# A change to a kernel

A Trainium2 kernel in raw Bass. Each change is traced through the code before it is run; then its result is given, and at the end why.

## The inputs

The reference program's inputs, by name, type and shape:

~~~text
x: float32 [4, 256, 256]
fside_BxSxS_0: float32 [4, 256, 256]
cond_512: float32 [4, 64]
L0_cond_w: float32 [256]
L0_cond_u: float32 [256]
L0_attn_W: float32 [256, 256]
L0_attn_g1: float32 [16]
L0_attn_g2: float32 [16]
L0_attn_g3: float32 [16]
L0_cond2_w: float32 [256]
L0_cond2_u: float32 [256]
L0_ffn_weight: bfloat16 [256, 256]
L0_ffn_bias: bfloat16 [256]
L1_cond_w: float32 [256]
L1_cond_u: float32 [256]
L1_attn_w_q: float32 [256, 256]
L1_attn_w_k: float32 [256, 256]
L1_attn_w_v: float32 [256, 256]
L1_attn_w_o: float32 [256, 256]
L1_cond2_w: float32 [256]
L1_cond2_u: float32 [256]
L1_ffn_w1: float32 [1024, 256]
L1_ffn_w2: float32 [256, 1024]
~~~

## The kernel

This version passes the check below. Parts that the changes do not touch are left out, as marked.

~~~python
from contextlib import ExitStack
import numpy as np
import concourse.bass as bass
from concourse import mybir
ALU = mybir.AluOpType
ACT = mybir.ActivationFunctionType
AX = mybir.AxisListType.X
F32 = mybir.dt.float32
BF16 = mybir.dt.bfloat16
FP8 = mybir.dt.float8e4
P = 128
B, T, C = 4, 256, 256
HALF = C // P
TT = T // P
SEG = HALF * T
N = B * SEG
H, D = 16, 16
SLOT = 32
CH = 4
PAIRS = H // 2
LAYERS = 4
HID = 4 * C
EXP30 = float(np.exp(np.float32(30.0)))
ROUND = 12582912.0
EPS_RMS = float(np.finfo(np.float32).eps)
EPS_Q8 = 1e-6
EPS_BIT = 1e-5
BLOCKED = -1e30
QSCALE = float(D) ** -0.5
# ... lines 30 to 46 stand in the diff
]
def build(nc, xT_d, kT_d, vec_d, cond_d, gains_d, gcol_d, attn0_d, ffn0_d, bias0_d, attn1_d, w1_d, w2_d,
          ident_d, rope_d, out_d):
    ctx = ExitStack()
    with ctx:
        def sb(name, shape, dt=F32):
            return ctx.enter_context(nc.sbuf_tensor(name, shape, dt))
        S = {n: ctx.enter_context(nc.semaphore(n)) for n in LOADS + STEPS}
        xT = sb("xT", [P, N])
        kT = sb("kT", [P, N])
        sg = sb("sg", [P, N])
        ek = sb("ek", [P, N])
        vf = sb("vf", [P, N])
        ekv = sb("ekv", [P, N])
        G = [sb(f"G{l}", [P, N]) for l in range(LAYERS)]
        EU = [sb(f"EU{i}", [P, N]) for i in range(2)]
        DT = [sb(f"DT{i}", [P, N + 8]) for i in range(2)]
        RING = 2
        mv = sb("mv", [P, RING, SEG])
        nf = sb("nf", [P, RING, SEG])
        nb = sb("nb", [P, RING, SEG])
        df = sb("df", [P, RING, SEG])
        db = sb("db", [P, RING, SEG])
        vec = sb("vec", [P, 2, LAYERS, HALF])
        cond = sb("cond", [P, B, 64])
        csum = sb("csum", [P, B])
        cth = sb("cth", [P, B])
        fb = sb("fb", [P, B])
        dtf = sb("dtf", [P, B])
        ew = sb("ew", [P, LAYERS, HALF])
        dw = sb("dw", [P, LAYERS, HALF])
        dec = sb("dec", [P, LAYERS, B, HALF])
        ident = sb("ident", [P, P])
        identb = sb("identb", [P, P], BF16)
        ones = sb("ones", [P, P])
        gains = sb("gains", [P, 3, D])
        gg = sb("gg", [P, D])
# ... lines 84 to 89 stand in the diff
        w8 = sb("w8", [P, HALF, C], BF16)
        w8q = sb("w8q", [P, HALF, C], FP8)
        bias8 = sb("bias8", [P, HALF], BF16)
        rope = sb("rope", [P, TT, 2, D])
# ... lines 94 to 112 stand in the diff
        qTb = [bfv[:, 0], bfv[:, 1]]
        kTb = [bfv[:, 2], bfv[:, 3]]
        rot1 = [nf[:, i, :].rearrange("p (h d) -> p h d", d=D) for i in range(2)]
# ... lines 116 to 134 left out
        PM = ctx.enter_context(nc.psum_tensor("PM", [P, 2, 512], F32))
        PO = ctx.enter_context(nc.psum_tensor("PO", [P, 2, 512], F32))
        def seg(b, lo=0, n=SEG):
            return slice(b * SEG + lo, b * SEG + lo + n)
# ... lines 139 to 146 left out
        def vt_col(buf, row):
# ... lines 148 to 155 stand in the diff
        def _(sp):
            for b in range(B):
                sp.dma_start(kT[:, seg(b)], kT_d[:, seg(b)]).then_inc(S[f"ld_k{b}"], 16)
                if b == 0:
                    sp.dma_start(cond[:], cond_d.partition_broadcast(P)).then_inc(S["ld_cond"], 16)
# ... lines 161 to 182 left out
        def _(pool):
            count = [0]
            def link(ins):
# ... lines 186 to 256 stand in the diff
            link(nc.gpsimd.memset(kp[half[0], :, kq, D + 1:D + 2], 1.0))
            link(nc.gpsimd.memset(kp[half[1], :, kq, D + 1:D + 2], 0.0))
            for p in SLOTS1:
                b, j = p // PAIRS + 2, p % PAIRS
                if j == 1 and b < B:
# ... lines 262 to 264 left out
                    for u in range(TT):
                        pool.wait_ge(S["rope_done"], TT * b + u + 1)
                        for n, rows in enumerate((kq, kk)):
                            dst = kp[:, b % 2, rows, :][:, u * H:(u + 1) * H, 0:D]
# ... lines 269 to 275 stand in the diff
                    nc.gpsimd.tensor_copy(kTb[b % 2], kT1[b % 3][:]).then_inc(S["kTb_done"], 1)
        @block.scalar
        def _(act):
# ... lines 279 to 291 left out
            def eu(l):
                if l >= 2:
                    act.wait_ge(S["den_ready"], B * (l - 1))
                for h in range(HALF):
                    nc.scalar.activation(halves(EU[l % 2])[:, :, h, :], halves(kT)[:, :, h, :], ACT.Exp,
                                         bias=vec[:, 1, l, h:h + 1]).then_inc(S["eu_done"], 1)
# ... lines 298 to 306 stand in the diff
                if b == 0:
                    act.wait_ge(S["ld_vec"], 16)
                    nc.scalar.activation(ew[:], vec[:, 0], ACT.Exp).then_inc(S["decay_exp"], 1)
                    act.wait_ge(S["decay_exp"], 1)
# ... lines 311 to 328 stand in the diff
                act.wait_ge(S["pads_set"], 4)
                nc.scalar.activation(rs[:], ss[:], ACT.Ln, scale=1.0 / D, bias=epsc[:]).then_inc(S["rs0_done"], 1)
                act.wait_ge(S["rs0_done"], 2 * b + 1)
                nc.scalar.activation(rs[:], rs[:], ACT.Exp, scale=-0.5).then_inc(S["rs0_done"], 1)
            def kT_copy(b):
                act.wait_ge(S["ktr0_done"], b + 1)
                if b >= 2:
# ... lines 336 to 347 stand in the diff
            kT_copy(0)
            act.wait_ge(S["gains_done"], 1)
            for p in range(SLOTS0):
                b, j = divmod(p, PAIRS)
# ... lines 352 to 372 stand in the diff
                tanh(1, b)
            for b in range(B):
                act.wait_ge(S["ffn0_done"], b + 1)
                nc.scalar.activation(y8[:, b], PS[:, b, :], ACT.Copy, scale=sc8[:, 5:6]).then_inc(S["y8_done"], 1)
            def weight_round(n):
                act.wait_ge(S["wscale_done"], 1)
                w = (w1f, w2f)[n]
                nc.scalar.activation(w, w, ACT.Copy, scale=wsc[:, 4 + n:5 + n],
                                     bias=ROUND).then_inc(S["wround_done"], 1)
            for p in SLOTS1:
                b, j = p // PAIRS, p % PAIRS
                if j == 0 and b + 2 < B:
                    tanh(2, b + 2)
# ... lines 386 to 415 stand in the diff
                        act.wait_ge(S["s1_done"], PAIRS * (bb - 2))
                    nc.scalar.activation(kT1[bb % 3][:], PM[:].rearrange("p k (c t) -> p (k c) t", t=T),
                                         ACT.Copy).then_inc(S["kT1_done"], 1)
                if j == 7 and 0 <= b + 1 < B:
                    bb = b + 1
# ... lines 421 to 455 left out
        def _(dve):
            count = [0]
            def link(ins):
                count[0] += 1
                ins.then_inc(S["dve_chain"], 1)
# ... lines 461 to 474 stand in the diff
                    dve.wait_ge(S["gate_ready"], n + 1 - RING)
                dve.wait_ge(S["decay_tile"], l + 1)
                dve.wait_ge(S["ekv_done"], b + 1)
                fwd = DT[l % 2][:, seg(b)]
                bwd = DT[l % 2][:, seg(b, 1)][:, ::-1]
                for out, src, back in ((df, ek, False), (db, ek, True), (nf, ekv, False), (nb, ekv, True)):
                    s = src[:, seg(b)]
                    nc.vector.tensor_tensor_scan(out[:, r][:, ::-1] if back else out[:, r], bwd if back else fwd,
                                                 s[:, ::-1] if back else s, 0.0, ALU.mult,
                                                 ALU.add).then_inc(S["scan_done"], 1)
                if n >= 1:
                    gate(n - 1)
            def gated(s, b):
                dve.wait_ge(S["tanh_done"], B * s + b + 1)
                dve.wait_ge(S["gate_ready"], B * s + b + 1)
                nc.vector.scalar_tensor_tensor(sg[:, seg(b)], sg[:, seg(b)], 1.0, G[s][:, seg(b)], ALU.add,
# ... lines 491 to 497 stand in the diff
                    dve.wait_ge(S["ktr0_done"], b - 1)
                    dve.wait_ge(S["v0_done"], b - 1)
                nc.vector.tensor_tensor(kp[:, b % 2, 0:TT * H, 0:D], PM[:, 0, :].rearrange("p (h d) -> p h d", d=D),
                                        rs[:, :, None].broadcast_to([P, TT * H, D]),
                                        ALU.mult).then_inc(S["k0_done"], 1)
            def q_scaled(b):
# ... lines 504 to 506 left out
                nc.vector.tensor_scalar(TP[2 + b % 2][:], TP[b % 2][:], gq[:], None,
                                        ALU.mult).then_inc(S["qT0_done"], 1)
            def residual(done, n, s, b):
                dve.wait_ge(S[done], n)
# ... lines 511 to 575 stand in the diff
                    dve.wait_ge(S["ld_ident"], 16)
                    link(nc.vector.tensor_copy(identb[:], ident[:]))
                    nc.vector.tensor_reduce(sc8[:, 0:1], w8[:].rearrange("p h c -> p (h c)"), AX, ALU.max,
# ... lines 579 to 599 left out
                nc.vector.tensor_tensor(xT[:, seg(b)], xT[:, seg(b)], y8[:, b], ALU.add).then_inc(S["x_done"], 1)
# ... lines 601 to 612 left out
            def negmax(n):
                b, j = divmod(n, PAIRS)
                dve.wait_ge(S["mx_mm_done"], n + 1)
                if j == 0:
                    dve.wait_ge(S["qtr_done"], b + 1)
# ... lines 618 to 636 stand in the diff
                dve.wait_ge(S["ld_w2"], 16)
                nc.vector.tensor_reduce(wsc[:, 1:2], w2f, AX, ALU.add,
# ... lines 639 to 645 stand in the diff
                w, q = ((w1f, w1q), (w2f, w2q))[n]
# ... lines 647 to 649 left out
            for p in SLOTS1:
# ... lines 651 to 653 left out
                if j == 0 and b + 2 < B:
                    if b == -2:
# ... lines 656 to 673 stand in the diff
                f = fs[:, b % 2]
# ... lines 675 to 746 left out
        def _(pe):
# ... lines 748 to 758 left out
            def turn(b, first, done, wait):
                for s, n in wait:
                    pe.wait_ge(S[s], n)
                for c in range(CH):
                    for u in range(TT):
                        src = kp[:, b % 2, first + u * H + 4 * c:first + u * H + 4 * c + 4, :]
                        at = (c % 2) * T + u * P
                        ins = nc.tensor.transpose(PM[:, c // 2, at:at + P], src.rearrange("p g s -> p (g s)"), ident[:])
                ins.then_inc(S[done], 1)
            def scores0(p):
# ... lines 769 to 774 left out
                for u in range(TT):
                    for i in range(2):
                        r = SLOT * (2 * (j % 2) + i)
                        ins = nc.tensor.matmul(PS[:, 2 * (p % 2) + i, u * T:(u + 1) * T],
# ... lines 779 to 813 stand in the diff
                for h in range(HALF):
                    for u in range(TT):
                        ins = nc.tensor.transpose(PM[:, 1, h * T + u * P:h * T + (u + 1) * P],
                                                  ytok[:, u, h * P:(h + 1) * P], ident[:])
                ins.then_inc(S[done], 1)
# ... lines 819 to 827 left out
            turn(0, 0, "ktr0_done", [("k0_done", 1)])
            for p in range(SLOTS0):
# ... lines 830 to 847 stand in the diff
                ins = nc.tensor.matmul(PM[:, 0, n * P:(n + 1) * P], sc8[:, n:n + 1].broadcast_to([P, P]), ident[:],
# ... lines 849 to 872 left out
            def project_v(b):
                pe.wait_ge(S["rope_done"], TT * b + 1)
                for u in range(TT):
                    for k in range(HALF):
                        ins = nc.tensor.matmul(PM[:, 0, u * C:(u + 1) * C], sg[:, seg(b, k * T + u * P, P)],
                                               w1a[:, k, 2, :], start=(k == 0), stop=(k == HALF - 1))
                ins.then_inc(S["vproj_done"], 1)
# ... lines 880 to 897 left out
            def scores1(p):
# ... lines 899 to 907 left out
                for at, v, u, rows in ((0, 0, 0, MASKED), (P, 0, 1, SHIFTED), (2 * P, 1, 1, MASKED)):
                    for i in range(2):
                        r = SLOT * (2 * (j % 2) + i)
# ... lines 911 to 934 stand in the diff
                if 0 <= p < B * PAIRS:
# ... lines 936 to 965 stand in the diff
                if b >= 1:
# ... lines 967 to 1066 left out
~~~

## The check

Each version is built for the chip and then run in the instruction-level simulator with its race detector on. The run must end, and the outputs must be finite and agree with the reference within bounds. A version can fail by a data race, a semaphore race, a deadlock, NaN or inf, wrong values, a read of memory that it has not written, or a refusal by the build. The simulator fills memory that was never written with NaN and refuses most reads of bytes that still belong to an earlier tile.

## Change 1, to the kernel above

~~~diff
--- before.py
+++ after.py
@@ -30,17 +30,17 @@
 LOADS = ["ld_k0", "ld_k1", "ld_k2", "ld_k3", "ld_x0", "ld_x1", "ld_x2", "ld_x3", "ld_vec", "ld_cond",
          "ld_ident", "ld_gains", "ld_gcol", "ld_attn0", "ld_ffn0", "ld_attn1", "ld_rope", "ld_w1", "ld_w2"]
 STEPS = [
-    "cond_sum", "cond_tanh", "decay_exp", "ek_raw", "ek_done", "ekv_done", "decay_tile", "eu_done",
+    "cond_sum", "cond_tanh", "decay_exp", "ek_raw", "ekv_done", "decay_ready", "decay_wide", "decay_tile", "eu_done",
     "pool_chain", "dve_chain", "act_chain", "pads_set",
-    "m_done", "scan_done", "num_ready", "den_ready", "ln_done", "rec_done", "gate_ready",
+    "m_done", "mv_done", "scan_done", "num_ready", "den_ready", "ln_done", "rec_done", "gate_ready",
     "tanh_done", "a_done", "x_done",
     "proj0_done", "sq0_done", "ss0_done", "rs0_done", "k0_done", "v0_done", "ktr0_done", "kT0_done", "qT0_done",
-    "gains_done", "qk0_done", "e0_done", "pv0_done", "v2_done", "pv2_done", "y0_done", "ytr0_done", "yT0_done",
-    "out0_done",
+    "gains_done", "ln_bias","qk0_done", "e0_done", "sums_done", "pv0_done", "y0_done", "ytr0_done", "yT0_done",
+    "out0_done", "vcols_done", "rows0_done", "turned0_done",
     "amax_done", "w8max_done", "w8bc_done", "w8_done", "xmax_done", "xbc_done", "xq8_done", "ffn0_done", "y8_done",
-    "qkproj_done", "vproj_done", "rope_done", "qkp_done", "v1_done", "qtr_done", "qTb_done", "ktr_done",
+    "qkproj_done", "vproj_done", "v_ones", "rope_done", "qkp_done", "v1_done", "qtr_done", "qTb_done", "ktr_done",
     "kT1_done", "kTb_done", "mx_mm_done", "negmax_done", "qre_done", "qT1_done", "s1_done", "e1_done",
-    "pv1_done", "y1_done", "ytr1_done", "yT1_done", "out1_done",
+    "pv1_done", "rows1_done", "turned1_done", "y1_done", "ytr1_done", "yT1_done", "out1_done",
     "wabs_done", "wsum_done", "wscale_done", "wround_done", "wq_done", "tok_done", "x3_done", "xqb_done",
     "xqtr_done", "xqT_done", "hid_done", "relu_done", "rowscale_done", "sqr_done", "hq_done", "hqtr_done",
     "hqT_done", "ffn1_done", "res_done", "stored0", "stored1",
@@ -84,6 +84,7 @@
         gmax = sb("gmax", [P, 1])
         negc = sb("negc", [P, 1])
         epsc = sb("epsc", [P, 1])
+        lnmin = sb("lnmin", [P, 1])
         gcol = sb("gcol", [P, 2])
         gq = sb("gq", [P, 1])
         w0 = sb("w0", [P, 2, HALF, C])
@@ -94,19 +95,20 @@
         kp = sb("kp", [P, 2, 2 * TT * H, SLOT])
         TP = [sb(f"TP{i}", [P, CH, T]) for i in range(4)]
         E = sb("E", [P, 4, 2, 2 * T])
-        vt = sb("vt", [P, 3, TT * H, D + 1])
-        v2 = sb("v2", [P, 2, TT * 4, D])
-        y1 = sb("y1", [P, 2, TT * 4, D])
-        rr = sb("rr", [P, 2, TT * 8])
+        vt = sb("vt", [P, 3, TT * H, 2 * D])
+        rsum = sb("rsum", [P, 2, 4, TT])
+        rrec = sb("rrec", [P, 4, 4, TT])
+        ytmp = sb("ytmp", [P, TT, 4, D])
+        yc = sb("yc", [P, 2, T])
         ytok = sb("ytok", [P, TT, C])
         yT = sb("yT", [P, HALF, T])
-        sq = sb("sq", [P, TT * H, D])
+        sq = kp[:, 0, TT * H:TT * H + TT * H // 2, :].rearrange("p a b -> p (a b)")
         ss = sb("ss", [P, TT * H])
         rs = sb("rs", [P, TT * H])
-        pm = sb("pm", [P, B])
-        sc8 = sb("sc8", [P, 8])
-        wsc = sb("wsc", [P, 8])
-        fs = sb("fs", [P, 2, 16, TT])
+        pm = cond[:, 1, 0:B]
+        sc8 = cond[:, 1, 8:16]
+        wsc = cond[:, 1, 16:24]
+        fs = cond[:, 0, :].rearrange("p (a b c) -> p a b c", a=2, b=16)
         qT1 = [TP[3], DT[0][:, 0:CH * T].rearrange("p (c t) -> p c t", c=CH)]
         kT1 = [TP[0], TP[1], TP[2]]
         bfv = DT[1][:, 0:2 * CH * T].bitcast(BF16).rearrange("p (n c t) -> p n c t", n=4, c=CH)
@@ -148,8 +150,8 @@
             return vt[:, buf, row, :]
         def head_rows(c, g):
             return 4 * c + g
-        SLOTS0 = B * PAIRS + 6
-        SLOTS1 = range(-2 * PAIRS, B * PAIRS + 6)
+        SLOTS0 = B * PAIRS + 8
+        SLOTS1 = range(-2 * PAIRS, B * PAIRS + 8)
         LEAD = 10
         block = ctx.enter_context(nc.Block())
         @block.sync
@@ -186,71 +188,68 @@
                 count[0] += 1
                 ins.then_inc(S["pool_chain"], 1)
                 pool.wait_ge(S["pool_chain"], count[0])
-            def decay_tile(l):
-                if l >= 2:
-                    pool.wait_ge(S["scan_done"], 4 * B * (l - 1))
-                link(nc.gpsimd.tensor_copy(DT[l % 2][:, 0:N].rearrange("p (s t) -> p s t", t=T),
-                                           dec[:, l].rearrange("p b h -> p (b h)")[:, :, None]
-                                           .broadcast_to([P, B * HALF, T])))
+            def decay_zero(l):
+                pool.wait_ge(S["decay_wide"], l + 1)
                 nc.gpsimd.memset(DT[l % 2][:, 0:N + 1:T], 0.0).then_inc(S["decay_tile"], 1)
             def wkv(n):
                 l, b, r = wkv_at(n)
                 m = EU[l % 2][:, seg(b)]
                 pool.wait_ge(S["m_done"], n + 1)
                 if n >= RING:
-                    pool.wait_ge(S["num_ready"], n + 1 - RING)
-                link(nc.gpsimd.tensor_tensor(mv[:, r], m, vf[:, seg(b)], ALU.mult))
+                    pool.wait_ge(S["gate_ready"], n + 1 - RING)
+                if n < B:
+                    nc.gpsimd.tensor_tensor(mv[:, r], m, vf[:, seg(b)], ALU.mult).then_inc(S["mv_done"], 1)
+                else:
+                    link(nc.gpsimd.tensor_tensor(mv[:, r], m, vf[:, seg(b)], ALU.mult))
                 pool.wait_ge(S["scan_done"], 4 * (n + 1))
                 link(nc.gpsimd.tensor_tensor(df[:, r], df[:, r], db[:, r], ALU.add))
-                link(nc.gpsimd.tensor_tensor(df[:, r], df[:, r], m, ALU.add))
-                nc.gpsimd.tensor_scalar(df[:, r], df[:, r], 1e-8, None, ALU.max).then_inc(S["den_ready"], 1)
-                link(nc.gpsimd.tensor_tensor(nf[:, r], nf[:, r], nb[:, r], ALU.add))
-                nc.gpsimd.tensor_tensor(nf[:, r], nf[:, r], mv[:, r], ALU.add).then_inc(S["num_ready"], 1)
-                if b == B - 1 and l + 2 < LAYERS:
-                    decay_tile(l + 2)
+                nc.gpsimd.tensor_tensor(df[:, r], df[:, r], m, ALU.add).then_inc(S["den_ready"], 1)
+                if n >= B:
+                    link(nc.gpsimd.tensor_tensor(nf[:, r], nf[:, r], nb[:, r], ALU.add))
+                    nc.gpsimd.tensor_tensor(nf[:, r], nf[:, r], mv[:, r], ALU.add).then_inc(S["num_ready"], 1)
             def v_rows(b):
                 pool.wait_ge(S["k0_done"], b + 1)
                 if b >= 2:
-                    pool.wait_ge(S["pv0_done"], PAIRS * (b - 1))
-                    pool.wait_ge(S["v2_done"], CH * (b - 1))
+                    pool.wait_ge(S["pv0_done"], CH * (b - 1))
                 nc.gpsimd.tensor_tensor(vt[:, b % 2, :, 0:D], kp[:, b % 2, 0:TT * H, 0:D],
                                         gains[:, 2, None, :].broadcast_to([P, TT * H, D]),
                                         ALU.mult).then_inc(S["v0_done"], 1)
-            nc.gpsimd.memset(kp[:], 0.0).then_inc(S["pads_set"], 1)
-            nc.gpsimd.memset(vt[:], 1.0).then_inc(S["pads_set"], 1)
-            nc.gpsimd.memset(ones[:], 1.0).then_inc(S["pads_set"], 1)
+            nc.gpsimd.memset(lnmin[:], 2.0 ** -60).then_inc(S["ln_bias"], 1)
             nc.gpsimd.memset(epsc[:], EPS_RMS).then_inc(S["pads_set"], 1)
             pool.wait_ge(S["cond_tanh"], 1)
-            link(nc.gpsimd.tensor_scalar(fb[:], cth[:], 0.05, 0.45, ALU.mult, ALU.add))
+            nc.gpsimd.tensor_scalar(fb[:], cth[:], 0.05, 0.45, ALU.mult, ALU.add).then_inc(S["decay_ready"], 1)
             link(nc.gpsimd.tensor_scalar(dtf[:], cth[:], 0.25, 0.75, ALU.mult, ALU.add))
             pool.wait_ge(S["decay_exp"], 2)
             for l in range(LAYERS):
-                link(nc.gpsimd.tensor_tensor(dec[:, l], dw[:, l, None, :].broadcast_to([P, B, HALF]),
-                                             dtf[:, :, None].broadcast_to([P, B, HALF]), ALU.mult))
-            decay_tile(0)
-            for b in range(B):
-                pool.wait_ge(S[f"ld_k{b}"], 16)
-                link(nc.gpsimd.tensor_scalar(vf[:, seg(b)], kT[:, seg(b)], fb[:, b:b + 1], None, ALU.mult))
-                pool.wait_ge(S["ek_done"], b + 1)
-                nc.gpsimd.tensor_tensor(ekv[:, seg(b)], ek[:, seg(b)], vf[:, seg(b)],
-                                        ALU.mult).then_inc(S["ekv_done"], 1)
+                nc.gpsimd.tensor_tensor(dec[:, l], dw[:, l, None, :].broadcast_to([P, B, HALF]),
+                                        dtf[:, :, None].broadcast_to([P, B, HALF]),
+                                        ALU.mult).then_inc(S["decay_ready"], 1)
+            decay_zero(0)
+            nc.gpsimd.memset(kp[:, 0], 0.0).then_inc(S["pads_set"], 1)
             wkv(0)
-            decay_tile(1)
             wkv(1)
+            decay_zero(1)
             wkv(2)
-            pool.wait_ge(S["pads_set"], 4)
+            nc.gpsimd.memset(kp[:, 1], 0.0).then_inc(S["pads_set"], 1)
             pool.wait_ge(S["ld_gains"], 16)
             v_rows(0)
             wkv(3)
+            decay_zero(2)
+            nc.gpsimd.memset(ones[:], 1.0).then_inc(S["pads_set"], 1)
             for p in range(B * PAIRS):
                 if wkv_slot(p) >= 0:
                     wkv(wkv_step(p))
+                if p == 12:
+                    decay_zero(3)
                 if p % PAIRS == 4 and p // PAIRS + 1 < B:
                     v_rows(p // PAIRS + 1)
             pool.wait_ge(S["ktr0_done"], B)
             pool.wait_ge(S["v0_done"], B)
             half = slice(0, P // 2), slice(P // 2, P)
             kq, kk = slice(0, TT * H), slice(TT * H, 2 * TT * H)
+            pool.wait_ge(S["pv0_done"], B * CH)
+            nc.gpsimd.memset(vt[:, :, :, D:2 * D], 1.0).then_inc(S["v_ones"], 1)
+            link(nc.gpsimd.memset(kp[:, 0, kk, :], 0.0))
             link(nc.gpsimd.memset(kp[:, :, kk, D:D + 1], 1.0))
             link(nc.gpsimd.memset(kp[half[0], :, kk, D + 1:D + 2], 0.0))
             link(nc.gpsimd.memset(kp[half[1], :, kk, D + 1:D + 2], BLOCKED))
@@ -269,7 +268,7 @@
                             nc.gpsimd.tensor_tensor(dst, rot1[u][:, n * H:(n + 1) * H, :],
                                                     rot2[u][:, n * H:(n + 1) * H, :],
                                                     ALU.add).then_inc(S["qkp_done"], 1)
-                if j == 5 and b < B:
+                if j == 3 and b < B:
                     pool.wait_ge(S["kT1_done"], b + 1)
                     if b >= 2:
                         pool.wait_ge(S["mx_mm_done"], PAIRS * (b - 1))
@@ -298,9 +297,16 @@
             def wkv(n):
                 l, b, r = wkv_at(n)
                 act.wait_ge(S["den_ready"], n + 1)
-                nc.scalar.activation(df[:, r], df[:, r], ACT.Ln).then_inc(S["ln_done"], 1)
+                nc.scalar.activation(df[:, r], df[:, r], ACT.Ln, bias=lnmin[:]).then_inc(S["ln_done"], 1)
                 act.wait_ge(S["ln_done"], n + 1)
                 nc.scalar.activation(df[:, r], df[:, r], ACT.Exp, scale=-1.0).then_inc(S["rec_done"], 1)
+            def decay_wide(l):
+                act.wait_ge(S["decay_ready"], 1 + LAYERS)
+                if l >= 2:
+                    act.wait_ge(S["scan_done"], 4 * B * (l - 1))
+                nc.scalar.activation(DT[l % 2][:, 0:N].rearrange("p (s t) -> p s t", t=T),
+                                     dec[:, l].rearrange("p b h -> p (b h)")[:, :, None]
+                                     .broadcast_to([P, B * HALF, T]), ACT.Copy).then_inc(S["decay_wide"], 1)
             for b in range(B):
                 act.wait_ge(S[f"ld_k{b}"], 16)
                 nc.scalar.activation(ek[:, seg(b)], kT[:, seg(b)], ACT.Exp).then_inc(S["ek_raw"], 1)
@@ -311,18 +317,21 @@
                     nc.scalar.activation(dw[:], ew[:], ACT.Exp, scale=-1.0).then_inc(S["decay_exp"], 1)
                     act.wait_ge(S["cond_sum"], 1)
                     nc.scalar.activation(cth[:], csum[:], ACT.Tanh, scale=0.5).then_inc(S["cond_tanh"], 1)
+            decay_wide(0)
             eu(0)
             for b in range(B):
                 tanh(0, b)
             nc.scalar.preload_act_table_set("natural_log_exp_and_others")
+            act.wait_ge(S["ln_bias"], 1)
             wkv(0)
+            decay_wide(1)
             eu(1)
             def rms(b):
                 act.wait_ge(S["proj0_done"], b + 1)
                 if b >= 1:
                     act.wait_ge(S["ss0_done"], b)
-                nc.scalar.activation(sq[:].rearrange("p h d -> p (h d)"), PM[:, 0, :],
-                                     ACT.Square).then_inc(S["sq0_done"], 1)
+                act.wait_ge(S["pads_set"], 2)
+                nc.scalar.activation(sq, PM[:, 0, :], ACT.Square).then_inc(S["sq0_done"], 1)
                 act.wait_ge(S["ss0_done"], b + 1)
                 if b >= 1:
                     act.wait_ge(S["k0_done"], b)
@@ -336,12 +345,17 @@
                     act.wait_ge(S["qk0_done"], PAIRS * (b - 1))
                 nc.scalar.activation(TP[b % 2][:], PM[:].rearrange("p k (c t) -> p (k c) t", t=T),
                                      ACT.Copy).then_inc(S["kT0_done"], 1)
-            def yT_copy(b):
-                act.wait_ge(S["ytr0_done"], b + 1)
+            def yT_copy(b, turned, used, done):
+                act.wait_ge(S[turned], b + 1)
                 if b >= 1:
-                    act.wait_ge(S["out0_done"], b)
+                    act.wait_ge(S[used], b)
                 nc.scalar.activation(yT[:], PM[:, 1, :].rearrange("p (h t) -> p h t", h=HALF),
-                                     ACT.Copy).then_inc(S["yT0_done"], 1)
+                                     ACT.Copy).then_inc(S[done], 1)
+            def rows_copy(q, ready, used, done):
+                act.wait_ge(S[ready], q + 1)
+                if q >= 2:
+                    act.wait_ge(S[used], q - 1)
+                nc.scalar.activation(yc[:, q % 2], PO[:, q % 2, 0:T], ACT.Copy).then_inc(S[done], 1)
             wkv(1)
             rms(0)
             wkv(2)
@@ -352,21 +366,26 @@
                 if p < B * PAIRS:
                     act.wait_ge(S["qk0_done"], p + 1)
                     if p >= 4:
-                        act.wait_ge(S["pv2_done"], (p - 4) // 2 + 1)
+                        act.wait_ge(S["pv0_done"], (p - 4) // 2 + 1)
                     nc.scalar.activation(E[:, p % 4], PS[:, 2 * (p % 2):2 * (p % 2) + 2, :], ACT.Exp,
                                          bias=negc[:]).then_inc(S["e0_done"], 1)
                 if p == 0:
                     wkv(3)
+                    decay_wide(2)
                 if 1 <= p <= B * PAIRS and wkv_slot(p - 1) >= 0:
                     wkv(wkv_step(p - 1))
+                if p % 2 == 0 and 0 <= p // 2 - 2 < B * CH:
+                    rows_copy(p // 2 - 2, "pv0_done", "turned0_done", "rows0_done")
                 if j == 2 and b + 1 < B:
                     rms(b + 1)
-                if j == 6 and b + 1 < B:
+                if j == 5 and b + 1 < B:
                     kT_copy(b + 1)
-                if j == 3 and 1 <= b:
-                    yT_copy(b - 1)
+                if j == 6 and 1 <= b:
+                    yT_copy(b - 1, "ytr0_done", "out0_done", "yT0_done")
                 if p == 5:
                     eu(2)
+                if p == 12:
+                    decay_wide(3)
                 if p == 14:
                     eu(3)
             for b in range(B):
@@ -386,30 +405,30 @@
                 if 0 <= p < B * PAIRS:
                     act.wait_ge(S["s1_done"], p + 1)
                     if p >= 4:
-                        act.wait_ge(S["pv1_done"], p - 3)
+                        act.wait_ge(S["pv1_done"], (p - 4) // 2 + 1)
                     nc.scalar.activation(E[:, p % 4, :, 0:384], PS[:, 0:2, 0:384], ACT.Exp,
                                          scale=QSCALE).then_inc(S["e1_done"], 1)
-                if j == 2 and b + 2 < B:
+                if p % 2 == 0 and 0 <= p // 2 - 2 < B * CH:
+                    rows_copy(p // 2 - 2, "pv1_done", "turned1_done", "rows1_done")
+                if j == 1 and b + 2 < B:
                     bb = b + 2
+                    if bb == 0:
+                        act.wait_ge(S["pv0_done"], B * CH)
                     act.wait_ge(S["vproj_done"], bb + 1)
                     if bb >= 3:
-                        act.wait_ge(S["pv1_done"], PAIRS * (bb - 2))
+                        act.wait_ge(S["pv1_done"], CH * (bb - 2))
                     nc.scalar.activation(vt[:, bb % 3, :, 0:D], PM[:, 0, :].rearrange("p (h d) -> p h d", d=D),
                                          ACT.Copy).then_inc(S["v1_done"], 1)
-                if j == 2 and b >= 1:
-                    act.wait_ge(S["ytr1_done"], b)
-                    if b >= 2:
-                        act.wait_ge(S["out1_done"], b - 1)
-                    nc.scalar.activation(yT[:], PM[:, 1, :].rearrange("p (h t) -> p h t", h=HALF),
-                                         ACT.Copy).then_inc(S["yT1_done"], 1)
-                if j == 4 and b + 2 < B:
+                if j == 6 and b >= 1:
+                    yT_copy(b - 1, "ytr1_done", "out1_done", "yT1_done")
+                if j == 2 and b + 2 < B:
                     bb = b + 2
                     act.wait_ge(S["qtr_done"], bb + 1)
                     if bb >= 2:
                         act.wait_ge(S["mx_mm_done"], PAIRS * (bb - 1))
                     nc.scalar.activation(qTb[bb % 2], PM[:].rearrange("p k (c t) -> p (k c) t", t=T),
                                          ACT.Copy).then_inc(S["qTb_done"], 1)
-                if j == 5 and b + 2 < B:
+                if j == 3 and b + 2 < B:
                     bb = b + 2
                     act.wait_ge(S["ktr_done"], bb + 1)
                     if bb >= 3:
@@ -461,14 +480,25 @@
                 dve.wait_ge(S["dve_chain"], count[0])
             def gate(n):
                 l, b, r = wkv_at(n)
-                dve.wait_ge(S["num_ready"], n + 1)
+                if n < B:
+                    link(nc.vector.tensor_tensor(nf[:, r], nf[:, r], nb[:, r], ALU.add))
+                    dve.wait_ge(S["mv_done"], n + 1)
+                    link(nc.vector.tensor_tensor(nf[:, r], nf[:, r], mv[:, r], ALU.add))
+                else:
+                    dve.wait_ge(S["num_ready"], n + 1 - B)
                 dve.wait_ge(S["rec_done"], n + 1)
-                nc.vector.tensor_tensor(G[l][:, seg(b)], nf[:, r], df[:, r], ALU.mult).then_inc(S["gate_ready"], 1)
+                nc.vector.scalar_tensor_tensor(G[l][:, seg(b)], df[:, r], 1e8, nf[:, r], ALU.min, ALU.mult).then_inc(S["gate_ready"], 1)
             def wkv(n):
                 l, b, r = wkv_at(n)
                 m = EU[l % 2][:, seg(b)]
+                if l == 0:
+                    dve.wait_ge(S["ek_raw"], b + 1)
+                    dve.wait_ge(S["decay_ready"], 1)
+                    link(nc.vector.tensor_scalar(vf[:, seg(b)], kT[:, seg(b)], fb[:, b:b + 1], None, ALU.mult))
+                    link(nc.vector.tensor_scalar(ek[:, seg(b)], ek[:, seg(b)], EXP30, None, ALU.min))
+                    nc.vector.tensor_tensor(ekv[:, seg(b)], ek[:, seg(b)], vf[:, seg(b)],
+                                            ALU.mult).then_inc(S["ekv_done"], 1)
                 dve.wait_ge(S["eu_done"], HALF * (l + 1))
-                dve.wait_ge(S["ek_done"], b + 1)
                 nc.vector.scalar_tensor_tensor(m, m, EXP30, ek[:, seg(b)], ALU.min,
                                                ALU.subtract).then_inc(S["m_done"], 1)
                 if n >= RING:
@@ -491,7 +521,7 @@
                                                ALU.mult).then_inc(S["a_done"], 1)
             def normed(b):
                 dve.wait_ge(S["sq0_done"], b + 1)
-                nc.vector.tensor_reduce(ss[:], sq[:], AX, ALU.add).then_inc(S["ss0_done"], 1)
+                nc.vector.tensor_reduce(ss[:], sq.rearrange("p (h d) -> p h d", d=D), AX, ALU.add).then_inc(S["ss0_done"], 1)
                 dve.wait_ge(S["rs0_done"], 2 * b + 2)
                 dve.wait_ge(S["pads_set"], 4)
                 if b >= 2:
@@ -511,65 +541,65 @@
                 nc.vector.tensor_tensor(xT[:, seg(b)], PM[:, 1, :], xT[:, seg(b)], ALU.add).then_inc(S["x_done"], 1)
             dve.wait_ge(S["ld_cond"], 16)
             nc.vector.tensor_reduce(csum[:], cond[:], AX, ALU.add).then_inc(S["cond_sum"], 1)
-            for b in range(B):
-                dve.wait_ge(S["ek_raw"], b + 1)
-                nc.vector.tensor_scalar(ek[:, seg(b)], ek[:, seg(b)], EXP30, None, ALU.min).then_inc(S["ek_done"], 1)
+            wkv(0)
             dve.wait_ge(S["ld_gains"], 16)
             dve.wait_ge(S["ld_gcol"], 16)
             link(nc.vector.tensor_scalar(gq[:], gcol[:, 0:1], gcol[:, 1:2], D ** -0.5, ALU.mult, ALU.mult))
             link(nc.vector.tensor_tensor(gg[:], gains[:, 0], gains[:, 1], ALU.mult))
             link(nc.vector.tensor_reduce(gmax[:], gg[:], AX, ALU.max, apply_absolute_value=True))
             nc.vector.tensor_scalar(negc[:], gmax[:], -(D ** 0.5), None, ALU.mult).then_inc(S["gains_done"], 1)
-            wkv(0)
             wkv(1)
             gated(0, 0)
             wkv(2)
             normed(0)
             wkv(3)
             q_scaled(0)
-            def group(q):
-                r = q % 2
-                rows = PO[:, r, 0:TT * 4 * (D + 1)].rearrange("p (h d) -> p h d", d=D + 1)
-                dve.wait_ge(S["pv0_done"], 2 * q + 2)
-                if q >= 2:
-                    dve.wait_ge(S["pv2_done"], q - 1)
-                link(nc.vector.reciprocal(rr[:, r, 0:TT * 4], rows[:, :, D]))
+            def sums(p):
+                q = p // 2
+                dve.wait_ge(S["e0_done"], p + 1)
+                ins = nc.vector.tensor_reduce(rsum[:, q % 2, 2 * (p % 2):2 * (p % 2) + 2, :],
+                                              E[:, p % 4].rearrange("p i (v t) -> p i v t", v=TT), AX, ALU.add)
+                ins.then_inc(S["sums_done"], 1)
+            def v_over_sums(q):
                 b, c = divmod(q, CH)
-                rb = rr[:, r, 0:TT * 4]
-                link(nc.vector.tensor_tensor(y1[:, r], rows[:, :, 0:D],
-                                             rb[:, :, None].broadcast_to([P, TT * 4, D]), ALU.mult))
-                for u in range(TT):
-                    ins = nc.vector.tensor_tensor(v2[:, r, 4 * u:4 * u + 4, :],
-                                                  vt[:, b % 2, u * H + 4 * c:u * H + 4 * c + 4, 0:D],
-                                                  rb[:, 4 * u:4 * u + 4, None].broadcast_to([P, 4, D]), ALU.mult)
-                    ins.then_inc(S["v2_done"], 1) if u == TT - 1 else link(ins)
+                dve.wait_ge(S["sums_done"], 2 * q + 2)
+                link(nc.vector.reciprocal(rrec[:, q % 4], rsum[:, q % 2]))
+                if c == 0:
+                    dve.wait_ge(S["v0_done"], b + 1)
+                rows = vt[:, b % 2].rearrange("p (v h) e -> p v h e", v=TT)[:, :, 4 * c:4 * c + 4, :]
+                nc.vector.tensor_tensor(rows[:, :, :, D:2 * D], rows[:, :, :, 0:D],
+                                        rrec[:, q % 4].rearrange("p g v -> p v g")[:, :, :, None]
+                                        .broadcast_to([P, TT, 4, D]), ALU.mult).then_inc(S["vcols_done"], 1)
             def group_out(q):
-                r = q % 2
                 b, c = divmod(q, CH)
-                dve.wait_ge(S["pv2_done"], q + 1)
+                rows = PO[:, q % 2, T:2 * T].rearrange("p (u g e) -> p u g e", u=TT, g=4)
+                dve.wait_ge(S["turned0_done"], q + 1)
+                link(nc.vector.tensor_tensor(ytmp[:], rows[:, :, :, 0:D],
+                                             rrec[:, q % 4].rearrange("p g u -> p u g")[:, :, :, None]
+                                             .broadcast_to([P, TT, 4, D]), ALU.mult))
                 if b >= 1 and c == 0:
                     dve.wait_ge(S["ytr0_done"], b)
-                nc.vector.tensor_tensor(ytok[:, :, c * 64:(c + 1) * 64],
-                                        PO[:, r, 256:256 + TT * 64].rearrange("p (u e) -> p u e", u=TT),
-                                        y1[:, r].rearrange("p (u g) d -> p u (g d)", u=TT),
-                                        ALU.add).then_inc(S["y0_done"], 1)
+                nc.vector.tensor_tensor(ytok[:, :, c * 64:(c + 1) * 64].rearrange("p u (g d) -> p u g d", g=4),
+                                        rows[:, :, :, D:2 * D], ytmp[:], ALU.add).then_inc(S["y0_done"], 1)
             for p in range(SLOTS0):
                 b, j = divmod(p, PAIRS)
                 if p < B * PAIRS and wkv_slot(p) >= 0:
                     wkv(wkv_step(p))
                 if p == B * PAIRS:
                     gate(LAYERS * B - 1)
-                if p % 2 == 0 and 0 <= p // 2 - 2 < B * CH:
-                    group_out(p // 2 - 2)
+                if 1 <= p <= B * PAIRS:
+                    sums(p - 1)
                 if p % 2 == 0 and 0 <= p // 2 - 1 < B * CH:
-                    group(p // 2 - 1)
-                if j == 1 and b + 1 < B:
+                    v_over_sums(p // 2 - 1)
+                if p % 2 == 0 and 0 <= p // 2 - 3 < B * CH:
+                    group_out(p // 2 - 3)
+                if j == 0 and b + 1 < B:
                     gated(0, b + 1)
-                if j == 3 and b + 1 < B:
+                if j == 2 and b + 1 < B:
                     normed(b + 1)
-                if j == 7 and b + 1 < B:
+                if j == 6 and b + 1 < B:
                     q_scaled(b + 1)
-                if j == 5 and b >= 1:
+                if j == 7 and b >= 1:
                     residual("out0_done", b, 0, b - 1)
                 if p == 2:
                     dve.wait_ge(S["ld_ffn0"], 32)
@@ -618,19 +648,17 @@
                 for u, (lo, hi) in enumerate(((0, P), (P, 3 * P))):
                     nc.vector.tensor_reduce(kp[:, b % 2, u * H + 2 * j:u * H + 2 * j + 2, D], PS[:, 2:4, lo:hi], AX,
                                             ALU.max, negate=True).then_inc(S["negmax_done"], 1)
-            def heads_out(m):
-                b, half = divmod(m, 2)
-                rows = PO[:, m % 2, 0:TT * 8 * (D + 1)].rearrange("p (h d) -> p h d", d=D + 1)
-                dve.wait_ge(S["pv1_done"], 4 * m + 4)
-                link(nc.vector.reciprocal(rr[:, m % 2], rows[:, :, D]))
-                if b >= 1 and half == 0:
+            def heads_out(q):
+                b, c = divmod(q, CH)
+                rows = PO[:, q % 2, T:2 * T].rearrange("p (u g e) -> p u g e", u=TT, g=4)
+                dve.wait_ge(S["turned1_done"], q + 1)
+                link(nc.vector.reciprocal(rrec[:, q % 4].rearrange("p g u -> p u g"), rows[:, :, :, D]))
+                if b >= 1 and c == 0:
                     dve.wait_ge(S["ytr1_done"], b)
-                for u in range(TT):
-                    ins = nc.vector.tensor_tensor(
-                        ytok[:, u, half * 128:(half + 1) * 128].rearrange("p (h d) -> p h d", d=D),
-                        rows[:, 8 * u:8 * u + 8, 0:D],
-                        rr[:, m % 2, 8 * u:8 * u + 8, None].broadcast_to([P, 8, D]), ALU.mult)
-                    ins.then_inc(S["y1_done"], 1) if u == TT - 1 else link(ins)
+                nc.vector.tensor_tensor(ytok[:, :, c * 64:(c + 1) * 64].rearrange("p u (g d) -> p u g d", g=4),
+                                        rows[:, :, :, 0:D],
+                                        rrec[:, q % 4].rearrange("p g u -> p u g")[:, :, :, None]
+                                        .broadcast_to([P, TT, 4, D]), ALU.mult).then_inc(S["y1_done"], 1)
             def weight_abs():
                 dve.wait_ge(S["ld_w1"], 16)
                 link(nc.vector.tensor_reduce(wsc[:, 0:1], w1f, AX, ALU.add, apply_absolute_value=True))
@@ -639,7 +667,7 @@
                                         apply_absolute_value=True).then_inc(S["wabs_done"], 1)
             def weight_scale():
                 dve.wait_ge(S["wsum_done"], 1)
-                link(nc.vector.tensor_scalar(wsc[:, 2:4], PO[:, 1, 508:510], 1.0 / (HID * C), EPS_BIT, ALU.mult,
+                link(nc.vector.tensor_scalar(wsc[:, 2:4], PO[:, 1, 0:2], 1.0 / (HID * C), EPS_BIT, ALU.mult,
                                              ALU.max))
                 nc.vector.reciprocal(wsc[:, 4:6], wsc[:, 2:4]).then_inc(S["wscale_done"], 1)
             def weight_ternary(n):
@@ -656,18 +684,16 @@
                         dve.wait_ge(S["ld_rope"], 16)
                     for u in range(TT):
                         rotary(b + 2, u)
-                if j == 1 and 1 <= b:
-                    heads_out(2 * b - 1)
-                if j == 5 and 0 <= b < B:
-                    heads_out(2 * b)
+                if p == 9:
+                    weight_scale()
                 if 0 <= p + LEAD < B * PAIRS:
                     negmax(p + LEAD)
-                if j == 3 and b >= 1:
+                if p % 2 == 0 and 0 <= p // 2 - 3 < B * CH:
+                    heads_out(p // 2 - 3)
+                if j == 7 and b >= 1:
                     residual("out1_done", b, 2, b - 1)
                 if p == 8:
                     weight_abs()
-                if p == 10:
-                    weight_scale()
                 if p in (14, 22):
                     weight_ternary((p - 14) // 8)
             def quantise(b):
@@ -779,35 +805,23 @@
                                                TP[b % 2][r:r + D, c, u * P:(u + 1) * P], TP[2 + b % 2][r:r + D, c, :],
                                                start=True, stop=True)
                 ins.then_inc(S["qk0_done"], 1)
-            def values0(p):
-                b, j = divmod(p, PAIRS)
-                c, q = j // 2, p // 2
-                pe.wait_ge(S["e0_done"], p + 1)
-                if j == 0:
-                    pe.wait_ge(S["v0_done"], b + 1)
-                if p % 2 == 0 and q >= 2:
+            def values0(q):
+                b, c = divmod(q, CH)
+                pe.wait_ge(S["vcols_done"], q + 1)
+                if q >= 2:
                     pe.wait_ge(S["y0_done"], q - 1)
-                for i in range(2):
-                    g = 2 * (j % 2) + i
-                    for u in range(TT):
-                        at = (4 * u + g) * (D + 1)
-                        for v in range(TT):
-                            ins = nc.tensor.matmul(PO[:, q % 2, at:at + D + 1],
-                                                   E[:, p % 4, i, v * T + u * P:v * T + (u + 1) * P],
-                                                   vt[:, b % 2, v * H + 4 * c + g, :],
-                                                   start=(v == 0), stop=(v == TT - 1))
+                for v in range(TT):
+                    for g in range(4):
+                        ins = nc.tensor.matmul(PO[SLOT * g:SLOT * (g + 1), q % 2, 0:T], vt[:, b % 2, v * H + 4 * c + g, :],
+                                               E[:, (2 * q + g // 2) % 4, g % 2, v * T:(v + 1) * T],
+                                               start=(v == 0), stop=(v == TT - 1))
                 ins.then_inc(S["pv0_done"], 1)
-            def values0_cols(q):
-                pe.wait_ge(S["v2_done"], q + 1)
-                for g in range(4):
-                    p, i = 2 * q + g // 2, g % 2
-                    for u in range(TT):
-                        at = 256 + (4 * u + g) * D
-                        for v in range(TT):
-                            ins = nc.tensor.matmul(PO[:, q % 2, at:at + D],
-                                                   E[:, p % 4, i, v * T + u * P:v * T + (u + 1) * P],
-                                                   v2[:, q % 2, 4 * v + g, :], start=(v == 0), stop=(v == TT - 1))
-                ins.then_inc(S["pv2_done"], 1)
+            def turn_rows(q, ready, done):
+                pe.wait_ge(S[ready], q + 1)
+                for u in range(TT):
+                    ins = nc.tensor.transpose(PO[:, q % 2, T + u * P:T + (u + 1) * P], yc[:, q % 2, u * P:(u + 1) * P],
+                                              ident[:])
+                ins.then_inc(S[done], 1)
             def turn_y(b, done, wait):
                 for s, n in wait:
                     pe.wait_ge(S[s], n)
@@ -830,18 +844,18 @@
                 b, j = divmod(p, PAIRS)
                 if p < B * PAIRS:
                     scores0(p)
-                if 1 <= p <= B * PAIRS:
-                    values0(p - 1)
+                if p % 2 == 1 and 0 <= (p - 5) // 2 < B * CH:
+                    turn_rows((p - 5) // 2, "rows0_done", "turned0_done")
                 if p % 2 == 1 and 0 <= (p - 3) // 2 < B * CH:
-                    values0_cols((p - 3) // 2)
-                if j == 2 and b + 1 < B:
+                    values0((p - 3) // 2)
+                if j == 1 and b + 1 < B:
                     project0(b + 1)
-                if j == 3 and b >= 1:
-                    turn_y(b - 1, "ytr0_done", [("y0_done", CH * b), ("kT0_done", min(b + 1, B))])
-                if j == 4 and b >= 1:
+                if j == 4 and b + 1 < B:
+                    turn(b + 1, 0, "ktr0_done", [("k0_done", b + 2)] + ([("x_done", b - 1)] if b >= 2 else []))
+                if j == 5 and b >= 1:
+                    turn_y(b - 1, "ytr0_done", [("y0_done", CH * b), ("kT0_done", min(b + 2, B))])
+                if j == 6 and b >= 1:
                     project_out(w0[:, 1], "yT0_done", b, "out0_done")
-                if j == 6 and b + 1 < B:
-                    turn(b + 1, 0, "ktr0_done", [("k0_done", b + 2), ("x_done", b)] if b else [("k0_done", b + 2)])
             pe.wait_ge(S["w8max_done"], 1)
             pe.wait_ge(S["xmax_done"], 1)
             for n in range(2):
@@ -911,24 +925,21 @@
                         ins = nc.tensor.matmul(PS[:, i, at:at + P], k[r:r + rows, c, v * P:(v + 1) * P],
                                                q[r:r + rows, c, u * P:(u + 1) * P], start=True, stop=True)
                 ins.then_inc(S["s1_done"], 1)
-            def values1(p):
-                b, j = divmod(p, PAIRS)
-                m = p // 4
-                pe.wait_ge(S["e1_done"], p + 1)
-                if j == 0:
+            def values1(q):
+                b, c = divmod(q, CH)
+                pe.wait_ge(S["e1_done"], 2 * q + 2)
+                if c == 0:
                     pe.wait_ge(S["v1_done"], b + 1)
-                if p % 4 == 0 and m >= 2:
-                    pe.wait_ge(S["y1_done"], m - 1)
-                if p == 12:
+                    pe.wait_ge(S["v_ones"], 1)
+                if q >= 2:
+                    pe.wait_ge(S["y1_done"], q - 1)
+                if q == 3:
                     pe.wait_ge(S["wscale_done"], 1)
-                for i in range(2):
-                    h = 2 * j + i
-                    for u, parts in ((0, ((0, 0),)), (1, ((0, P), (1, 2 * P)))):
-                        at = (8 * u + h % 8) * (D + 1)
-                        for n, (v, col) in enumerate(parts):
-                            ins = nc.tensor.matmul(PO[:, m % 2, at:at + D + 1], E[:, p % 4, i, col:col + P],
-                                                   vt[:, b % 3, v * H + h, :], start=(n == 0),
-                                                   stop=(n == len(parts) - 1))
+                for v, q0, col in ((0, 0, 0), (1, P, 2 * P)):
+                    for g in range(4):
+                        ins = nc.tensor.matmul(PO[SLOT * g:SLOT * (g + 1), q % 2, q0:T], vt[:, b % 3, v * H + 4 * c + g, :],
+                                               E[:, (2 * q + g // 2) % 4, g % 2, col:col + T - q0],
+                                               start=(v == 0), stop=(v == TT - 1))
                 ins.then_inc(S["pv1_done"], 1)
             for p in SLOTS1:
                 b, j = p // PAIRS, p % PAIRS
@@ -936,30 +947,32 @@
                     scores1(p)
                 if 0 <= p + LEAD < B * PAIRS:
                     maxima(p + LEAD)
-                if 1 <= p <= B * PAIRS:
-                    values1(p - 1)
+                if p == 9:
+                    pe.wait_ge(S["wabs_done"], 1)
+                    pe.wait_ge(S["pads_set"], 4)
+                    pe.wait_ge(S["y1_done"], 2)
+                    nc.tensor.matmul(PO[:, 1, 0:2], ones[:], wsc[:, 0:2], start=True, stop=True)\
+                        .then_inc(S["wsum_done"], 1)
+                if p % 2 == 1 and 0 <= (p - 5) // 2 < B * CH:
+                    turn_rows((p - 5) // 2, "rows1_done", "turned1_done")
+                if p % 2 == 1 and 0 <= (p - 3) // 2 < B * CH:
+                    values1((p - 3) // 2)
                 if j == 0 and b + 2 < B:
                     project_qk(b + 2)
+                if j == 1 and b + 2 < B:
+                    project_v(b + 2)
                 if j == 2 and b + 2 < B:
-                    project_v(b + 2)
-                if j == 2 and b >= 1:
-                    turn_y(b - 1, "ytr1_done", [("y1_done", 2 * b), ("rope_done", min(TT * (b + 3), TT * B)),
+                    turn(b + 2, 0, "qtr_done", [("qkp_done", 2 * TT * (b + 3)), ("v1_done", b + 3)])
+                if j == 3 and b + 2 < B:
+                    turn(b + 2, TT * H, "ktr_done", [("qTb_done", b + 3)])
+                if j == 5 and b >= 1:
+                    turn_y(b - 1, "ytr1_done", [("y1_done", CH * b), ("kT1_done", min(b + 3, B)),
                                                 ("qT1_done", min(b + 1, B))])
-                if j == 3 and b >= 1:
+                if j == 6 and b >= 1:
                     project_out(w1a[:, :, 3, :], "yT1_done", b, "out1_done")
-                if j == 4 and b + 2 < B:
-                    turn(b + 2, 0, "qtr_done", [("qkp_done", 2 * TT * (b + 3)), ("v1_done", b + 3)]
+                if j == 7 and 0 <= b + 1 < B:
+                    turn(b + 1, 0, "qre_done", [("negmax_done", 2 * PAIRS * (b + 2)), ("kT1_done", min(b + 3, B))]
                          + ([("x_done", 2 * B + b)] if b >= 1 else []))
-                if j == 5 and b + 2 < B:
-                    turn(b + 2, TT * H, "ktr_done", [("qTb_done", b + 3)])
-                if j == 7 and 0 <= b + 1 < B:
-                    turn(b + 1, 0, "qre_done", [("negmax_done", 2 * PAIRS * (b + 2)),
-                                                ("kT1_done", min(b + 3, B))])
-                if p == 9:
-                    pe.wait_ge(S["wabs_done"], 1)
-                    pe.wait_ge(S["y1_done"], 2)
-                    nc.tensor.matmul(PO[:, 1, 508:510], ones[:], wsc[:, 0:2], start=True, stop=True,
-                                     skip_group_check=True).then_inc(S["wsum_done"], 1)
             def token_rows(b):
                 pe.wait_ge(S["a_done"], 3 * B + b + 1)
                 pe.wait_ge(S["x_done"], 3 * B if b == 0 else 3 * B)
~~~

### Trace

1. Hunks in order.
 - STEPS: `ek_done`, `v2_done`, `pv2_done` dropped; `decay_ready`, `decay_wide`, `mv_done`, `ln_bias`, `sums_done`, `vcols_done`, `rows0_done`, `turned0_done`, `rows1_done`, `turned1_done`, `v_ones` added.
 - Buffers: `lnmin` added; `vt` widened to 2*D columns; `rsum`, `rrec`, `ytmp`, `yc` replace `v2`, `y1`, `rr`; `sq` becomes a view of `kp[:, 0]`; `pm`, `sc8`, `wsc`, `fs` become views of `cond`.
 - SLOTS0 and SLOTS1 grow by two.
 - Pool: wide decay writes move to ACT; `ek`/`vf`/`ekv` work moves to DVE; `kp` memset is split; the four `pads_set` increments are spread out.
 - ACT: Ln gets a bias; `decay_wide`, `rows_copy` and a general `yT_copy` are added.
 - DVE: `gate` does its own numerator sum for n < B; `wkv` does the exponentials for l == 0; `sums`, `v_over_sums`, `group_out`, `heads_out` rewritten.
 - PE: `values0`, `values1` produce transposed outputs in PO, `turn_rows` turns them back; slot positions shift.

2. The start-up decay path. Pool increments `decay_ready` once for `fb` and four times for `dec[:, l]`, total 5. ACT's `decay_wide(0)` waits for `1 + LAYERS` = 5. It follows the ACT lines giving `decay_exp` 2 and `cond_tanh` 1, which Pool needs for those five. `decay_zero(0)` waits `decay_wide` >= 1 and then increments `decay_tile` to 1, which DVE's `wkv(0)` wants as `l + 1`. No cycle arises: ACT reaches `decay_wide(0)` without needing the decay tile.

3. Does DVE's new `wkv(0)` read `fb` or `ek` too early? It waits `ek_raw` >= 1 and `decay_ready` >= 1. The first increment of `decay_ready` is the one on `fb`, and Pool issues `dtf` and `dec` after it. `ek_raw` comes from an ACT instruction that stands behind the wait on `ld_k0`, so `kT` has landed too. `vf` and the clamped `ek` are linked before `ekv`. Writer precedes reader in each case.

4. `gate(0)` reads `nf` and `nb` written by DVE's own scans, with no `scan_done` wait in front. It is called inside `wkv(1)`, and `wkv(1)` with l == 0 contains `link(nc.vector.tensor_scalar(vf...))`, a wait on a DVE instruction issued after the scans of n = 0. ScalarE, VectorE and GpSimdE queues are strict FIFO in the Trainium skill's PSUM page, so that wait stands between them. The wait on `mv_done` >= 1 covers `mv`, and `rec_done` covers `df`.

5. Now the `pads_set` counts, since their increments moved. The printed increments on Pool, in order:
 - `nc.gpsimd.memset(epsc[:], EPS_RMS)` gives 1, at the top.
 - `nc.gpsimd.memset(kp[:, 0], 0.0)` gives 2, after `decay_zero(0)`.
 - `nc.gpsimd.memset(kp[:, 1], 0.0)` gives 3, after `wkv(2)`.
 - `nc.gpsimd.memset(ones[:], 1.0)` gives 4, after `v_rows(0)`, `wkv(3)` and `decay_zero(2)`.
 The total is 4, as before, when `kp`, `vt`, `ones` and `epsc` were all set at the top before any wait.

6. Who waits for 4? ACT's `rms(b)` keeps `act.wait_ge(S["pads_set"], 4)` just before the Ln into `rs`. The added `act.wait_ge(S["pads_set"], 2)` stands earlier, before Square, and does not replace it. DVE's `normed(b)` keeps `dve.wait_ge(S["pads_set"], 4)` ahead of its `k0_done` increment. PE waits 4 at p == 9 of the later loop, far off.

7. Question: can Pool reach the fourth memset without those two? Pool's order is `wkv(2)`, memset `kp[:, 1]`, wait `ld_gains`, `v_rows(0)`. The first line of `v_rows(0)` is `pool.wait_ge(S["k0_done"], b + 1)`, that is >= 1. `k0_done` is incremented by the `tensor_tensor` into `kp[:, b % 2, 0:TT * H, 0:D]` in `normed`, and its first increment is in `normed(0)`.

8. Hand run up to that point.
 - Pool: `wkv(0)`, `wkv(1)`, `decay_zero(1)` (with `decay_wide` 2 from ACT), `wkv(2)` waits `m_done` 3, `gate_ready` 1, `scan_done` 12. DVE supplies these from `wkv(0)`, `wkv(1)`, `gated(0, 0)`, `wkv(2)`, so Pool passes, `pads_set` becomes 3, and Pool stops at `k0_done` >= 1 with value 0.
 - ACT: `wkv(0)`, `decay_wide(1)`, `eu(1)`, `wkv(1)`, then `rms(0)`: `pads_set` >= 2 holds, Square runs, `sq0_done` = 1, `ss0_done` 1 comes from DVE, then ACT stops at `pads_set` >= 4 with value 3. `rs0_done` stays 0.
 - DVE: `normed(0)` reduces `sq`, `ss0_done` = 1, then stops at `rs0_done` >= 2; behind that stands `pads_set` >= 4 too.
 Pool needs `k0_done`, DVE needs `rs0_done` and `pads_set` 4, ACT needs `pads_set` 4, and only Pool's later memset of `ones` supplies it. The cycle closes with every engine at a wait.

9. Could another increment rescue it? No other printed line increments `pads_set`, and PE's `turn(0, 0, "ktr0_done", [("k0_done", 1)])` waits on the same `k0_done`. The old Pool code waited `pads_set` 4 right after its own four memsets, which fits a total of 4 from Pool. Lines left out of ACT and DVE could hold an increment, but nothing printed suggests one. The semaphore value is the same on any timing, so the stop does not depend on schedule.

10. Remaining places, briefly. `sq` as `kp[:, 0, 32:48, :]` is 16 * 32 = 512 columns, matching PM's 512, and ACT's wait on `pads_set` 2 orders it after the zeroing. `cond` views have 64 columns per row: `fs` is 2*16*2 = 64 and `wsc` ends at 24, so they fit. `values0` writes 32-partition blocks of PO at 0, 32, 64, 96 with a 32-column `vt` operand, which matches column tile starts in the tensor engine page of the Trainium skill. `ln_bias` is incremented at Pool's start and awaited before ACT's `wkv(0)`. None of these is met before step 8 as a failure.

11. Weighing. The early code traced up to the stop shows no race or unwritten read, and the operand shapes examined are legal. The certain fault is the circular wait: `ones` is set behind `v_rows(0)`, while the producers of `k0_done` still demand all four pads. The forecast is a deadlock early in the layer-0 attention start.

Verdict before the run: it deadlocks (chance of passing: 3 in 100).

### Result

The version deadlocked.

~~~text
DeadlockException: Deadlock detected!
simulate(): machine quiescent with 46 timeline(s) still parked — deadlock:
  core 0 I-1024: parked on SemWait { wait: SyncWait { sync_type: semaphore, id: 146, ant_name: Some("rs0_done"), wait_mode: sem_ge_imm, wait_value: Some(2), wait_reg: None }, receive_overhead_ns: 11 }
  core 0 I-133: parked on SemWait { wait: SyncWait { sync_type: semaphore, id: 147, ant_name: Some("k0_done"), wait_mode: sem_ge_imm, wait_value: Some(1), wait_reg: None }, receive_overhead_ns: 35 }
  core 0 I-2038: parked on SemWait { wait: SyncWait { sync_type: semaphore, id: 147, ant_name: Some("k0_done"), wait_mode: sem_ge_imm, wait_value: Some(1), wait_reg: None }, receive_overhead_ns: 29 }
[cut]
~~~

## Trying a fix

Steps 5 to 8 found this fault. The three printed parks fit step 8's stop: `rs0_done` at 2 is the wait in `normed(0)`, and the two on `k0_done` at 1 are likely `v_rows(0)` and PE's `turn`. The rest is cut. The `ones` memset must precede `v_rows(0)`.

~~~diff
--- before.py
+++ after.py
@@ -232,9 +232,9 @@
             wkv(2)
             nc.gpsimd.memset(kp[:, 1], 0.0).then_inc(S["pads_set"], 1)
+            nc.gpsimd.memset(ones[:], 1.0).then_inc(S["pads_set"], 1)
             pool.wait_ge(S["ld_gains"], 16)
             v_rows(0)
             wkv(3)
             decay_zero(2)
-            nc.gpsimd.memset(ones[:], 1.0).then_inc(S["pads_set"], 1)
             for p in range(B * PAIRS):
                 if wkv_slot(p) >= 0:
~~~

Pool now raises `pads_set` to 4 after its `wkv(2)`, which needs only work that DVE and ACT issue before `normed(0)` and the wait for 4 in `rms(0)`. The total stays 4, and 2 still means that `epsc` and `kp[:, 0]` are set. The slot order of both attention loops closes no cycle as recounted. The main risk is a second fault behind this early stop, in left-out waits or in the reused buffers. Chance of passing: 77 in 100.

The patched version failed with a data race.

~~~text
RaceCondition: Single-core race (core 0)
WRITE(ytmp) without proper synchronization with prior op READ(ytmp) which is DVE instruction #234, but this WRITE is only synchronized with DVE instructions through #233.
Prior Instruction I-1439 : DVE TensorTensor wait:S[dve_chain]>=50 out=[dt.float32@ytok_set+64:[[512, 128], [256, 2], [1, 64]]] in=[dt.float32@PO_set+784:[[1024, 128], [32, 8], [1, 16]], dt.float32@ytmp_set:[[128, 128], [1, 128]]] op=AluOpType.add  update:S[y0_done]++1
Current Instruction I-1441 : DVE TensorTensor wait:S[turned0_done]>=15 out=[dt.float32@ytmp_set:[[128, 128], [1, 128]]] in=[dt.float32@PO_set+256:[[1024, 128], [32, 8], [1, 16]], dt.float32@rrec_set+16:[[32, 128], [1, 2], [2, 4], [0, 16]]] op=AluOpType.mult  update:S[dve_chain]++1
~~~

### A second try, on top of the first

The first fault is gone, since the check now reports a race that the deadlock hid. The prior instruction I-1439 is the final add of `group_out`, which reads `ytmp` and raises `y0_done`. The current I-1441 overwrites `ytmp` behind `turned0_done` >= 15, so it belongs to `group_out(14)` at p == 34, and the read to `group_out(13)` at p == 32. Up to p == 32, the linked reciprocal of `v_over_sums` stands between two calls and is waited for. Its last q is 15, at p == 32, before `group_out(13)`, so nothing orders the last calls. The change brought in the single `ytmp` without a wait on its reader. `group_out(15)` has the same gap. A wait on `y0_done` >= q before the multiply covers all; `rrec` in `heads_out` is safe through its links.

~~~diff
--- before.py
+++ after.py
@@ -575,4 +575,6 @@
                 rows = PO[:, q % 2, T:2 * T].rearrange("p (u g e) -> p u g e", u=TT, g=4)
                 dve.wait_ge(S["turned0_done"], q + 1)
+                if q >= 1:
+                    dve.wait_ge(S["y0_done"], q)
                 link(nc.vector.tensor_tensor(ytmp[:], rows[:, :, :, 0:D],
                                              rrec[:, q % 4].rearrange("p g u -> p u g")[:, :, :, None]
~~~

Each `group_out` raises `y0_done` once, so q increments mean that the calls 0 to q - 1 have finished reading `ytmp`. All of them stand earlier on the same engine, so the wait closes no cycle, and later increments are ordered after it. `rsum`, `yc` and `rrec` recount as ordered, and layer 1 uses no `ytmp`. What remains is a third fault in the layer-1 part or in left-out waits. Chance of passing: 80 in 100.

The patched version passed the check.

The runs confirm both repairs: the deadlock went with the first, the race with the second; the version was not run on a chip. The patch cures both; for q up to 13 its `y0_done` wait repeats order that the links already gave. It keeps the change: it moves the `ones` memset and adds that wait. "The `ones` memset must precede `v_rows(0)`" is false: the `pads_set` waits for 4 in `rms` and `normed` could ask for 3, as neither waiter reads `ones`.

## Why change 1 failed

The rule for the first fault comes from the code: a wait whose only missing increment stands behind it in the cycle never ends. Before the change, all four memsets stood first on Pool, ahead of any wait, and that protected the same waits. A chip would hang too; not run.

The second fault has its own rule: a buffer that is written again needs its last reader ordered before the write. The check does not take program order on DVE for that order. Before the change each group had one of two halves of `y1`, and its linked steps and `pv2_done` waits stood between uses.

The trace in hindsight. Steps 5 to 8 decided the deadlock: the recount of `pads_set` and the hand run, which the first message fits.

Step 9 is false in "waited `pads_set` 4 right after its own four memsets": that Pool wait stood after `wkv(2)`, and the memsets were at Pool's top. The conclusion stands.

Step 1 slips twice: the clamp of `ek` was on DVE before the change, so only the `vf` and `ekv` work moved there from Pool, and `wkv` on DVE does that work and the clamp for l == 0, while the exponential stays on ACT. The verdict does not rest on either.

Step 8's "every engine at a wait" was not traced for the sync engine. Step 9 left unprinted ACT and DVE lines open; the deadlock settles that nothing there broke this cycle.

Steps 3 and 4 lean on `wkv_at`, whose body is left out. The trace did not examine rewriting `ytmp` in `group_out`. The run after the first try showed that this was a real second fault, hidden by the deadlock, and the patched version, with its `y0_done` wait, passed.

To carry over. When a change moves one of several increments of a shared counting semaphore later on its engine, recount it for every waiter, and check that the moved increment does not stand behind a wait which one of those waiters must satisfy. When a buffer is reused across loop steps, check the last steps too, where work that ordered the earlier ones no longer runs.
